# A change to a kernel

A Trainium2 kernel in raw Bass. Each change is traced through the code before it is run; then its result is given, and at the end why.

## The inputs

From the reference program:

~~~python
kernel_name = 'mk_perceiver_d1_seqx_r2_f82b91'
~~~

The reference program's inputs, by name, type and shape:

~~~text
x: float32 [16, 64, 512]
ctx_1024: float32 [16, 1601, 512]
mask_1x1xSxS2_if1: int32 [1, 1, 64, 1601]
L0_xattn_w_q: float32 [512, 512]
L0_xattn_b_q: float32 [512]
L0_xattn_w_k: float32 [512, 512]
L0_xattn_b_k: float32 [512]
L0_xattn_w_v: float32 [512, 512]
L0_xattn_b_v: float32 [512]
L0_xattn_w_o: float32 [512, 512]
L0_xattn_b_o: float32 [512]
L0_attn_wq: float32 [512, 512]
L0_attn_bq: float32 [512]
L0_attn_wk: float32 [512, 512]
L0_attn_bk: float32 [512]
L0_attn_wv: float32 [512, 512]
L0_attn_bv: float32 [512]
L0_attn_wo: float32 [512, 512]
L0_attn_bo: float32 [512]
L0_attn_rot_cos: float32 [2048, 16]
L0_attn_rot_sin: float32 [2048, 16]
L0_ffn_w_gate: float32 [2048, 512]
L0_ffn_w_up: float32 [2048, 512]
L0_ffn_w_down: float32 [512, 2048]
~~~

## The kernel

This version passes the check below. Parts that the changes do not touch are left out, as marked.

~~~python
from contextlib import ExitStack
import numpy as np
import concourse.bass as bass
import concourse.mybir as mybir
P = 128
B, S, D = 16, 64, 512
H, DK = 16, 32
S2 = 1601
FF = 2048
NC = D // DK
FFN_W = FF * D // 128
KC = D // P
ROWS = B * S
RT = ROWS // P
G = D // P
# ... lines 16 to 21 stand in the diff
TILE_COLS = [min(S2P, TILE_OFF[j] + P * TILE_CHUNKS[j]) - TILE_OFF[j] for j in range(TILES)]
TILE_MAX = max(TILE_COLS)
TILE_C0 = [sum(TILE_CHUNKS[:j]) for j in range(TILES)]
LATE_V = range(TILE_C0[-1], CH)
EARLY_K = range(0, 2)
# ... lines 27 to 32 stand in the diff
F32 = mybir.dt.float32
F32R = mybir.dt.float32r
BF16 = mybir.dt.bfloat16
I32 = mybir.dt.int32
ALU = mybir.AluOpType
ACT = mybir.ActivationFunctionType
AX = mybir.AxisListType
def chunk_rows(c):
    return min(P, S2 - P * c)
class Ring:
    def __init__(self, banks, engines):
        self.banks, self.engines = banks, engines
    def bank(self, n):
        return self.banks[n % len(self.banks)]
    def emptied(self, n):
        return sum(e == self.engines[n] for e in self.engines[:n + 1])
# ... lines 49 to 65 left out
def build(nc, x, ctx, mask, xw_q, xb_q, xw_k, xb_k, xw_v, xb_v, xw_o, xb_o,
          aw_q, ab_q, aw_k, ab_k, aw_v, ab_v, aw_o, ab_o, rot_c, rot_s,
          w_gate, w_up, w_down, out):
    with ExitStack() as whole:
        def sem(name):
            return whole.enter_context(nc.semaphore(name))
        PS = whole.enter_context(nc.psum_tensor("PS", [P, 8, BANK], F32))
        base = -(-nc.sbuf_base // 32) * 32
        size = (nc.sbuf_usable_end - base) // 32 * 32
        whole.enter_context(nc.sbuf_tensor("slab", [P, size], mybir.dt.uint8))
        base = -(-base // 32) * 32
        class Area:
            def __init__(self, start, end=size):
                self.at, self.end = start, end
            def put(self, name, shape, dt=F32):
                n = int(np.prod(shape[1:])) * (2 if dt == BF16 else 4)
                t = nc.alloc_sbuf_tensor_at(name, shape, dt, offset=base + self.at)
                self.at += -(-n // 32) * 32
                assert self.at <= self.end, (name, self.at, self.end)
                return t
# ... lines 86 to 111 stand in the diff
        w_raw = [pre.put(f"w_raw{i}", [P, KC, D]) for i in range(2)]
        stat, mv = pre.put("stat", [P, RT, 6]), pre.put("mv", [P, RT, 2])
        rt_ = [pre.put(f"rt{i}", [P, RT]) for i in range(5)]
        any_rep = pre.put("any_rep", [P, P])
# ... lines 116 to 123 stand in the diff
        rc, rs, qgain = (two.put(n, [P, 1]) for n in ("rc", "rs", "qgain"))
        rsq = two.put("rsq", [P, 2])
        st2, mv2 = two.put("st2", [P, RT, 6]), two.put("mv2", [P, RT, 2])
        r2 = [two.put(f"r2_{i}", [P, RT]) for i in range(5)]
        m2, l2 = two.put("m2", [P, 2, 8]), two.put("l2", [P, 2, 8])
        rl2 = two.put("rl2", [P, 2, H, 4])
        wsum, wtot, wmean, wscale = (two.put(n, [P, 3]) for n in ("wsum", "wtot", "wmean", "wscale"))
        am, qs, dq = (two.put(n, [P, RT]) for n in ("am", "qs", "dq"))
        dq_gate, dq_up = two.put("dq_gate", [P, RT]), two.put("dq_up", [P, RT])
# ... lines 133 to 142 stand in the diff
        k2 = late.put("k2", [P, ROWS // 4, NC])
# ... lines 144 to 157 stand in the diff
        ffn = Area(raw_a_at, raw_a_at + 4 * FFN_W)
        gated = [ffn.put(f"gated{i}", [P, FF]) for i in range(2)]
        gq = [ffn.put(f"gq{i}", [P, FF], BF16) for i in range(2)]
        gqT = [ffn.put(f"gqT{i}", [P, FF // P, P], BF16) for i in range(2)]
        w_loaded = [sem(f"w_loaded{i}") for i in range(2)]
        x_loaded = sem("x_loaded")
        small_loaded = sem("small_loaded")
        mask_loaded = sem("mask_loaded")
# ... lines 166 to 168 left out
        ln_step = sem("ln_step")
        ln_sqrt = sem("ln_sqrt")
        x_normed = sem("x_normed")
        bias_ready = sem("bias_ready")
        mask_step = sem("mask_step")
        q_ready = sem("q_ready")
        c_loaded = [sem(f"c_loaded{i}") for i in range(2)]
        hi_ready, lo_ready = sem("hi_ready"), sem("lo_ready")
# ... lines 177 to 184 stand in the diff
        pv_done = sem("pv_done")
        o_taken = sem("o_taken")
        exp_done = sem("exp_done")
        rinv_ready = sem("rinv_ready")
        prob_ready = sem("prob_ready")
        emptied = {"act": emptied_act, "dve": emptied_dve}
        SB0 = 0
# ... lines 192 to 204 stand in the diff
            else:
                prev, back = max(m for m in range(NF) if m % 3 == n), 1
            e = ring.engines[prev]
            pe.wait_ge(emptied[e], b * NE[e] + (PRE_E[e] + ring.emptied(prev) - back * NE[e]))
        def wait_fill_emptied(eng, b, n):
            e = ring.engines[n]
# ... lines 211 to 218 stand in the diff
                pe.matmul(psum, lh, rh, start=(i == 0), stop=False)
                pe.matmul(psum, lh, rl, start=False, stop=False)
                last = pe.matmul(psum, ll, rh, start=False, stop=(i == n - 1))
            return last
        def key_fill(pe, bank, j, g):
            cols = TILE_COLS[j]
            gs = slice(g * P, (g + 1) * P)
            return split_products(pe, PS[:, bank, 0:cols], [
                (wk_hi[:, k, gs], wk_lo[:, k, gs], c_hi[j % 2][:, k, 0:cols], c_lo[j % 2][:, k, 0:cols])
                for k in range(KC)])
        def value_fill(pe, bank, j, c):
            m = chunk_rows(c)
            cs = slice((c - TILE_C0[j]) * P, (c - TILE_C0[j]) * P + m)
            return split_products(pe, PS[0:m, bank, :], [
                (c_hi[j % 2][:, k, cs], c_lo[j % 2][:, k, cs], wv_hi[:, k, :], wv_lo[:, k, :])
                for k in range(KC)])
        def pe_batch(pe, b, last):
            fills = body_fills[last]
            at = {f: n for n, f in enumerate(fills)}
# ... lines 238 to 250 stand in the diff
                for q in range(4):
                    n = at[("t", p, q)]
                    wait_bank_free(pe, b, n)
                    for c in range(4 * q, min(4 * q + 4, CH)):
                        m = chunk_rows(c)
                        mm = pe.transpose(PS[0:m, ring.bank(n), (c % 4) * P:(c % 4) * P + P],
                                          prob[p % 2][:, c * P:c * P + m], ident[:, :])
                    mm.then_inc(filled, 1)
            def weigh(g, half):
                if half == 0:
                    for q in range(4):
                        wait_fill_emptied(pe, b, at[("t", 2 * g + 1, q)])
                    pe.wait_ge(o_taken, b * G + (g + 1))
                for c in (range(0, 7), range(7, CH))[half]:
                    m = chunk_rows(c)
                    for i in range(2):
                        p = 2 * g + i
                        mm = pe.matmul(PS[64 * i:64 * i + 64, OB, 0:P],
                                       v_sb[0:m, c, 64 * p:64 * p + 64], probT[p % 4][0:m, c, :],
                                       start=(c == 0), stop=(c == CH - 1))
                if half == 1:
                    mm.then_inc(pv_done, 1)
            def keys(j, groups):
                for g in groups:
                    n = at[("k", j, g)]
                    wait_bank_free(pe, b, n)
                    key_fill(pe, ring.bank(n), j, g).then_inc(filled, 1)
            def values(j, chunks):
                for c in chunks:
                    n = at[("v", j, c)]
                    wait_bank_free(pe, b, n)
                    value_fill(pe, ring.bank(n), j, c).then_inc(filled, 1)
            for j in range(TILES):
                if j:
                    pe.wait_ge(hi_ready, b * TILES + (j + 1))
                    pe.wait_ge(lo_ready, b * TILES + (j + 1))
# ... lines 287 to 298 left out
            weigh(G - 2, 1)
            if not last:
                pe.wait_ge(hi_ready, b * TILES + (TILES + 1))
                pe.wait_ge(lo_ready, b * TILES + (TILES + 1))
                keys(0, EARLY_K)
            turn(PAIRS - 1)
            if not last:
# ... lines 306 to 329 stand in the diff
                m = chunk_rows(i)
                ins = copy(eng_name, eng, v_sb[0:m, i, :], PS[0:m, ring.bank(n), :])
            else:
                if j >= 4:
                    eng.wait_ge(pv_done, b * G + j // 2)
                else:
                    eng.wait_ge(pv_done, b * G + 1)
                if i < 3:
                    dst = probT[j % 4][:, 4 * i:4 * i + 4, :].rearrange("p c n -> p (c n)")
                    src = PS[:, ring.bank(n), :]
                else:
                    m = chunk_rows(CH - 1)
                    dst, src = probT[j % 4][0:m, CH - 1, :], PS[0:m, ring.bank(n), 0:P]
                ins = copy(eng_name, eng, dst, src)
            ins.then_inc(emptied[eng_name], 1)
        def side_batch(eng_name, eng, b, last):
            fills = body_fills[last]
            at = {f: n for n, f in enumerate(fills)}
# ... lines 348 to 354 stand in the diff
                cols = TILE_COLS[jj]
                hi = c_hi[jj % 2][:, :, 0:cols]
                eng.wait_ge(tile_done_fill(b, j - 2)[0], tile_done_fill(b, j - 2)[1])
                if eng_name == "act":
                    eng.wait_ge(c_loaded[jj % 2], b * (16 * TILES // 2) + 16 * (nb * TILES // 2 + jj // 2 + 1))
                    eng.activation(hi, c_raw[jj % 2][:, :, 0:cols], ACT.Copy).then_inc(hi_ready, 1)
                else:
                    eng.wait_ge(hi_ready, b * TILES + (j + 1))
                    eng.tensor_tensor(c_lo[jj % 2][:, :, 0:cols], c_raw[jj % 2][:, :, 0:cols],
                                      hi.bitcast(F32), ALU.subtract).then_inc(lo_ready, 1)
            def tile_done_fill(b, j):
                n = at[("v", j, TILE_C0[j] + TILE_CHUNKS[j] - 1)]
                return filled, b * NF + (PRE_F + n + 1)
            def soften(p):
                if eng_name == "dve":
                    eng.wait_ge(qk_done, b * PAIRS + (p + 1))
# ... lines 371 to 377 stand in the diff
                    eng.activation(prob[p % 2][:, :], prob[p % 2][:, :], ACT.Exp, scale=-1.0,
                                   bias=nmax[:, p % 2:p % 2 + 1],
                                   accum_out=rsum[:, p % 2:p % 2 + 1]).then_inc(exp_done, 1)
            def normalise(p):
                if eng_name == "dve":
                    eng.wait_ge(exp_done, b * PAIRS + (p + 1))
                    eng.reciprocal(rinv[:, p % 2:p % 2 + 1], rsum[:, p % 2:p % 2 + 1]).then_inc(rinv_ready, 1)
                    eng.wait_ge(rinv_ready, b * PAIRS + (p + 1))
                    eng.tensor_scalar(prob[p % 2][:, :], prob[p % 2][:, :], rinv[:, p % 2:p % 2 + 1], None,
                                      ALU.mult).then_inc(prob_ready, 1)
            def take_output(g):
                if eng_name == "act":
                    eng.wait_ge(pv_done, b * G + (g + 2))
                    for i in range(4):
                        r = slice(32 * i, 32 * i + 32)
                        ins = eng.activation(featT[r, g, bass.ds(b * S, S)],
                                             PS[r, OB, 64 * (i % 2):64 * (i % 2) + 64],
                                             ACT.Identity, bias=bv_col[r, g:g + 1])
                    ins.then_inc(o_taken, 1)
# ... lines 397 to 417 left out
            take_output(G - 2)
            if not last:
                empty(lambda f: f[0] == "k" and f[1] == 0 and f[2] in EARLY_K)
            empty(lambda f: f[0] == "t" and f[1] == PAIRS - 1)
            if not last:
# ... lines 423 to 436 stand in the diff
            src = ctx[b, :, :, TILE_OFF[j]:TILE_OFF[j] + cols] if isinstance(b, int) else \
                ctx[bass.ds(b, 1), :, :, TILE_OFF[j]:TILE_OFF[j] + cols].rearrange("o p k c -> p (o k) c")
            sp.dma_start(c_raw[j % 2][:, :, 0:cols], src).then_inc(c_loaded[j % 2], 16)
        def empty_pre(name, eng, n, f):
            src = PS[:, pre_ring.bank(n), :]
            eng.wait_ge(filled, n + 1)
            if f[0] == "x":
                t = f[1]
                ins = copy(name, eng, x_nT[:, :, t * P:(t + 1) * P], src.rearrange("p (k c) -> p k c", k=KC))
            elif f[0] == "q":
                _, g, h = f
                dst = featT[:, g, h * BANK:(h + 1) * BANK]
                if name == "act":
                    eng.wait_ge(bias_ready, 1)
                    ins = eng.activation(dst, src, ACT.Identity, scale=-QSCALE, bias=bq_neg[:, g:g + 1])
                else:
                    ins = eng.tensor_scalar(dst, src, bq_col[:, g:g + 1], -QSCALE, ALU.add, ALU.mult)
# ... lines 454 to 465 stand in the diff
            def link(ins):
                n[0] += 1
                ins.then_inc(step, 1)
            dve.wait_ge(loaded, value)
            for t in range(RT):
                link(dve.bn_stats(stat[:, t, :], src[:, t, :]))
            for t in range(RT):
                dve.wait_ge(step, base + t + 1)
                ins = dve.bn_aggr(mv[:, t, :], stat[:, t, :])
            link(ins)
            dve.wait_ge(step, n[0])
            link(dve.tensor_scalar(r[0][:, :], mv[:, :, 1], EPS, None, ALU.add))
            dve.wait_ge(sqrt_sem, sqrt_value)
            link(dve.reciprocal(r[2][:, :], r[1][:, :]))
            dve.wait_ge(step, n[0])
            link(dve.tensor_tensor(r[3][:, :], r[0][:, :], r[2][:, :], ALU.mult))
            dve.wait_ge(step, n[0])
            link(dve.tensor_tensor(r[2][:, :], r[1][:, :], r[3][:, :], ALU.add))
            dve.wait_ge(step, n[0])
            link(dve.tensor_scalar(r[3][:, :], r[2][:, :], 0.5, None, ALU.mult))
            dve.wait_ge(step, n[0])
            link(dve.reciprocal(r[4][:, :], r[3][:, :]))
            dve.wait_ge(step, n[0])
            return n[0]
# ... lines 490 to 521 left out
        ring2 = Ring([0, 1, 2, 3], [f[2] for f in FILLS2])
        FILLS3 = [("o", t, "act") for t in range(RT)] + [("z", t, "dve") for t in range(RT)] \
            + [("x", t, "act") for t in range(RT)]
        for t in range(RT + 1):
            if t < RT:
                FILLS3 += [(w, (t, n), e) for n in range(FF // BANK) for w, e in (("gate", "act"), ("up", "dve"))]
            if t >= 1:
                FILLS3 += [("g", (t - 1, n), "act") for n in range(2)] + [("down", t - 1, "dve")]
        ring3 = Ring([4, 5, 6, 7], [f[2] for f in FILLS3])
# ... lines 531 to 536 stand in the diff
                if n >= len(r.banks):
                    prev = n - len(r.banks)
                    pe.wait_ge(em[r.engines[prev]], r.emptied(prev))
            def chunks4(psum, lhs, rhs):
                for k in range(KC):
                    mm = pe.matmul(psum, lhs(k), rhs(k), start=(k == 0), stop=(k == KC - 1))
                return mm
            pe.wait_ge(o_taken, B * G + 1)
            for n, (kind, t, _) in enumerate(FILLS2):
                ring_wait(ring2, emptied2, n)
                bank = PS[:, ring2.bank(n), :]
                rows = slice(t * P, (t + 1) * P)
                if kind == "y":
                    if t == 0:
                        pe.wait_ge(aw_loaded["xo"], 16)
                    mm = chunks4(bank, lambda k: featT[:, k, rows], lambda k: aw["xo"][:, k, :])
                elif kind == "h":
                    pe.wait_ge(h_ready, t + 1)
                    for k in range(KC):
                        mm = pe.transpose(bank[:, k * P:(k + 1) * P], h_sb[:, t, k * P:(k + 1) * P], ident[:, :])
                elif kind == "v":
# ... lines 558 to 560 left out
                    mm = chunks4(bank, lambda k: featT[:, k, rows], lambda k: aw["v"][:, k, :])
                else:
                    if t == 0:
                        pe.wait_ge(aw_loaded[kind], 16)
                    for half in range(2):
                        c = 2 * t + half
                        for k in range(KC):
                            for j in range(4):
                                mm = pe.matmul(bank[32 * j:32 * j + 32, half * 256:half * 256 + 256],
# ... lines 570 to 572 left out
                mm.then_inc(filled2, 1)
            pe.wait_ge(emptied2["act"], ring2.engines.count("act"))
            pe.wait_ge(emptied2["dve"], ring2.engines.count("dve"))
            for st in range(STEPS + 2):
                if st < STEPS:
# ... lines 578 to 581 left out
                    for hh in range(2):
                        for i in range(2):
                            at = ((2 * u + i) * H + 2 * hp + hh) * 4
                            mm = pe.matmul(PS[64 * i:64 * i + 64, 4 + st % 2, hh * 256:hh * 256 + 256],
# ... lines 586 to 589 left out
                if 1 <= st <= STEPS:
# ... lines 591 to 595 left out
                    for q in range(4):
                        mm = pe.transpose(PS[:, 6 + t % 2, q * P:(q + 1) * P], src[:, q * P:(q + 1) * P], ident[:, :])
# ... lines 598 to 660 left out
        def act_tail(act):
            act.wait_ge(ln2_step, RT + 2)
            act.activation(r2[1][:, :], r2[0][:, :], ACT.Sqrt).then_inc(ln2_sqrt, 1)
            for n, (kind, t, e) in enumerate(FILLS2):
# ... lines 665 to 670 left out
                if kind == "h":
                    ins = act.activation(featT[:, :, t * P:(t + 1) * P], src.rearrange("p (k c) -> p k c", k=KC), ACT.Copy)
                else:
                    for half in range(2):
                        c = 2 * t + half
                        ins = act.activation(q2[:, :, c], src[:, half * 256:half * 256 + 256], ACT.Identity,
                                             scale=qgain[:, 0:1], bias=bq_s[:, c:c + 1])
                ins.then_inc(emptied2["act"], 1)
            def scale_weights(i, raw):
                act.wait_ge(wmean_step, 2 * i + 2)
                for q in range(4):
                    part = slice(q * FF, (q + 1) * FF)
                    act.activation(raw[:, part], raw[:, part], ACT.Copy, scale=wscale[:, i:i + 1],
                                   bias=MAGIC).then_inc(w_scaled, 1)
# ... lines 685 to 700 left out
            for n, (kind, t, e) in enumerate(FILLS3):
# ... lines 702 to 708 left out
                if kind == "o":
                    ins = act.activation(featT[:, :, t * P:(t + 1) * P], src.rearrange("p (k c) -> p k c", k=KC), ACT.Copy)
                elif kind == "x":
                    ins = act.activation(hqT[:, :, t * P:(t + 1) * P],
                                         src.bitcast(BF16)[:, 0:D].rearrange("p (k c) -> p k c", k=KC), ACT.Copy)
                elif kind == "gate":
# ... lines 715 to 717 left out
                    ins = act.activation(gated[t % 2][:, i * BANK:(i + 1) * BANK], src, ACT.Silu,
                                         scale=dq_gate[:, t:t + 1])
                else:
                    t, i = t
                    ins = act.activation(gqT[t % 2][:, 8 * i:8 * i + 8, :].rearrange("p c r -> p (c r)"),
                                         src.bitcast(BF16), ACT.Copy)
# ... lines 724 to 729 stand in the diff
            for t in range(RT):
                pool.wait_ge(h_ready, t + 1)
                pool.tensor_tensor(x_res[:, t, :], x_res[:, t, :], bias_rep["o"][:, :], ALU.add).then_inc(o_added, 1)
            def total(i):
                pool.wait_ge(wsum_ready, i + 1)
                pool.partition_all_reduce(wtot[:, i:i + 1], wsum[:, i:i + 1], P,
                                          bass.bass_isa.ReduceOp.add).then_inc(wtot_ready, 1)
            pool.wait_ge(quarter_ready, 1)
            pool.wait_ge(emptied2["dve"], ring2.engines.count("dve"))
            k2v = k2[:, :, :].rearrange("p (b h r) c -> p b h (r c)", b=4, h=H)
            for st in range(STEPS):
# ... lines 741 to 743 left out
                for j in range(4):
                    ins = pool.tensor_scalar(kd[st % 2][:, :, :, j, :], k2v[:, 2 * u:2 * u + 2, 2 * hp:2 * hp + 2, :],
                                             quarter[:, j:j + 1], 0.0, ALU.mult, ALU.add)
                ins.then_inc(kd_ready, 1)
                if st in TOTAL_STEPS:
                    total(TOTAL_STEPS.index(st))
        def dve_tail(dve):
            for n, (kind, t, e) in enumerate(FILLS2):
                if kind == "h" and t == 0:
                    dve.tensor_reduce(quarter[:, :], ident[:, :].rearrange("p (j c) -> p j c", j=4), AX.X,
                                      ALU.add).then_inc(quarter_ready, 1)
                    layernorm_stats(dve, x_res, emptied2["dve"], RT, st2, mv2, r2, ln2_step, ln2_sqrt, 1, 0)
                    for i in range(RT):
                        dve.tensor_scalar(h_sb[:, i, :], x_res[:, i, :], mv2[:, i, 0:1], r2[4][:, i:i + 1],
                                          ALU.subtract, ALU.mult).then_inc(h_ready, 1)
                    dve.tensor_tensor(rsq[:, 0:1], rc[:, :], rc[:, :], ALU.mult).then_inc(gain_step, 1)
                    dve.tensor_tensor(rsq[:, 1:2], rs[:, :], rs[:, :], ALU.mult).then_inc(gain_step, 1)
                    dve.wait_ge(gain_step, 2)
                    dve.tensor_scalar(qgain[:, :], rsq[:, 0:1], rsq[:, 1:2], QSCALE, ALU.add,
                                      ALU.mult).then_inc(gain_step, 1)
                    dve.wait_ge(gain_step, 3)
                    dve.tensor_scalar(bq_s[:, :], bq_c[:, :], qgain[:, 0:1], None, ALU.mult).then_inc(gain_step, 1)
# ... lines 766 to 768 left out
                if kind == "y":
                    dve.wait_ge(xo_added, t + 1)
                    dve.wait_ge(filled2, n + 1)
                    ins = dve.tensor_tensor(x_res[:, t, :], src, x_res[:, t, :], ALU.add)
                elif kind == "v":
# ... lines 774 to 776 left out
                    ins = dve.tensor_tensor(vst[t % 2][:, :], src, bias_rep["v"][:, :], ALU.add)
                else:
                    dve.wait_ge(filled2, n + 1)
                    for half in range(2):
                        c = 2 * t + half
                        ins = dve.tensor_scalar(k2[:, :, c], src[:, half * 256:half * 256 + 256],
# ... lines 783 to 850 left out
            for n, (kind, t, e) in enumerate(FILLS3):
# ... lines 852 to 880 left out
                if kind == "z":
                    dve.wait_ge(o_added, t + 1)
                    dve.wait_ge(filled3, n + 1)
                    dve.tensor_tensor(x_res[:, t, :], src, x_res[:, t, :], ALU.add).then_inc(emptied3["dve"], 1)
                elif kind == "up":
# ... lines 886 to 889 left out
                    dve.scalar_tensor_tensor(out=g, in0=src, scalar=dq_up[:, t:t + 1], in1=g, op0=ALU.mult,
                                             op1=ALU.mult).then_inc(emptied3["dve"], 1)
                    if i == FF // BANK - 1:
# ... lines 893 to 900 left out
                        dve.tensor_scalar(dq2[:, t:t + 1], am2[:, t:t + 1], wmean[:, 2:3], 1.0 / 127.0, ALU.mult,
                                          ALU.mult).then_inc(gquant_step, 1)
                        dve.wait_ge(gquant_step, 4 * t + 4)
                        dve.tensor_scalar(qs2[:, t:t + 1], qs2[:, t:t + 1], 127.0, None, ALU.mult).then_inc(grounded, 1)
                        dve.wait_ge(grounded, 2 * t + 1)
                        dve.tensor_scalar(row, row, qs2[:, t:t + 1], MAGIC, ALU.mult, ALU.add).then_inc(grounded, 1)
# ... lines 907 to 909 left out
                        dve.tensor_scalar(gq[t % 2][:, :], row, -MAGIC, 127.0, ALU.add,
                                          ALU.min).then_inc(gquantised, 1)
                else:
                    dve.wait_ge(filled3, n + 1)
# ... lines 914 to 926 stand in the diff
                sp.wait_ge(emptied2["dve"], ring2.emptied(at2[("v", t)]))
                sp.dma_start(v_rows[t], vst[t % 2][:, :]).then_inc(v_stored[t % 2], 16)
            for i in range(2):
                sp.wait_ge(v_stored[i], 16 * RT // 2)
            v_keys = v_scratch.rearrange("r d -> (r d)").rearrange("(jj par bh t d) -> jj par t bh d",
                                                                   jj=2, par=2, t=S, d=DK)
            for jj in range(2):
                for par in range(2):
                    sp.dma_start(v2[64 * par:64 * par + 64, jj, :, :, :].rearrange("p b h d -> p (b h) d"),
                                 v_keys[jj, par]).then_inc(v2_loaded, 16)
            sp.wait_ge(filled2, len(FILLS2))
            sp.dma_start(raw_up[:, :], w_up).then_inc(raw_loaded[1], 16)
            sp.wait_ge(tern_ready, 1)
            sp.dma_start(raw_a[:, :], w_down).then_inc(raw_loaded[2], 16)
            out_rows = out.rearrange("(t p) d -> t p d", p=P)
            for t in range(RT):
                sp.wait_ge(emptied3["dve"], ring3.emptied(at3[("down", t)]))
                sp.dma_start(out_rows[t], x_res[:, t, :]).then_inc(stored, 16)
            sp.wait_ge(stored, 16 * RT)
        block = whole.enter_context(nc.Block())
        @block.sync
        def _(sp):
            weights = [xw_k, xw_v, xw_q]
# ... lines 950 to 968 stand in the diff
            batch(B - 1, True)
            sync_tail(sp)
        @block.gpsimd
        def _(pool):
            pool.memset(ident[:, :], 0.0).then_inc(ident_zero, 1)
            pool.wait_ge(ident_zero, 1)
# ... lines 975 to 981 stand in the diff
            def w_high(i, dst):
                act.wait_ge(w_loaded[i], 16)
                act.activation(dst[:, :, :], w_raw[i][:, :, :], ACT.Copy).then_inc(w_hi_ready, 1)
            def first_tile(j):
                act.wait_ge(c_loaded[j], 16)
                act.activation(c_hi[j][:, :, 0:TILE_COLS[j]], c_raw[j][:, :, 0:TILE_COLS[j]],
                               ACT.Copy).then_inc(hi_ready, 1)
            w_high(0, wk_hi)
            first_tile(0)
            w_high(1, wv_hi)
            act.wait_ge(ln_step, RT + 2)
# ... lines 993 to 999 stand in the diff
            with act.Fori(0, B - 1) as b:
                side_batch("act", act, b, False)
            side_batch("act", act, B - 1, True)
            act_tail(act)
        @block.vector
        def _(dve):
            def w_low(i, dst, hi):
                dve.wait_ge(w_hi_ready, i + 1)
                dve.tensor_tensor(dst[:, :, :], w_raw[i][:, :, :], hi[:, :, :].bitcast(F32),
                                  ALU.subtract).then_inc(w_lo_ready, 1)
            def first_tile(j):
                dve.wait_ge(hi_ready, j + 1)
                dve.tensor_tensor(c_lo[j][:, :, 0:TILE_COLS[j]], c_raw[j][:, :, 0:TILE_COLS[j]],
                                  c_hi[j][:, :, 0:TILE_COLS[j]].bitcast(F32), ALU.subtract).then_inc(lo_ready, 1)
# ... lines 1014 to 1031 stand in the diff
            dve.wait_ge(ones_ready, 1)
            dve.tensor_scalar(any_rep[:, :], any_rep[:, :], any_key[:, 0:1], None, ALU.mult).then_inc(capped, 1)
            for n, f in enumerate(PRE_FILLS):
# ... lines 1035 to 1044 stand in the diff
            dve_tail(dve)
        @block.tensor
        def _(pe):
            pe.wait_ge(consts_ready, 1)
            for n, f in enumerate(PRE_FILLS):
                if n >= 3:
                    e = pre_ring.engines[n - 3]
                    pe.wait_ge(emptied[e], pre_ring.emptied(n - 3))
                bank = pre_ring.bank(n)
                if f[0] == "x":
                    t = f[1]
                    pe.wait_ge(x_normed, t + 1)
                    for k in range(KC):
                        mm = pe.transpose(PS[:, bank, k * P:(k + 1) * P], x_n[:, t, k * P:(k + 1) * P], ident[:, :])
                    mm.then_inc(filled, 1)
                elif f[0] == "q":
# ... lines 1061 to 1065 left out
                    for k in range(KC):
                        mm = pe.matmul(PS[:, bank, :], w_raw[0][:, k, g * P:(g + 1) * P],
                                       x_nT[:, k, h * BANK:(h + 1) * BANK], start=(k == 0), stop=(k == KC - 1))
                    mm.then_inc(filled, 1)
                else:
                    pe.wait_ge(w_hi_ready, 1)
                    pe.wait_ge(w_lo_ready, 1)
                    pe.wait_ge(hi_ready, 1)
                    pe.wait_ge(lo_ready, 1)
                    key_fill(pe, bank, 0, f[2]).then_inc(filled, 1)
            pe.wait_ge(capped, 1)
            pe.matmul(PS[:, OB, 0:S], any_rep[0:S, :], ident[0:S, 0:S], start=True, stop=True).then_inc(pv_done, 1)
# ... lines 1078 to 1125 left out
~~~

## The check

Each version is built for the chip and then run in the instruction-level simulator with its race detector on. The run must end, and the outputs must be finite and agree with the reference within bounds. A version can fail by a data race, a semaphore race, a deadlock, NaN or inf, wrong values, a read of memory that it has not written, or a refusal by the build. The simulator fills memory that was never written with NaN and refuses most reads of bytes that still belong to an earlier tile.

## Change 1, to the kernel above

~~~diff
--- before.py
+++ after.py
@@ -16,6 +16,9 @@
 PAIRS = H // 2
 CH = -(-S2 // P)
 S2P = S2 + S2 % 2
+SB = 4
+SW = -(-S2P // (2 * SB)) * 2
+S2W = SB * SW
 TILE_CHUNKS = [3, 3, 3, 4]
 TILES = len(TILE_CHUNKS)
 TILE_OFF = [P * sum(TILE_CHUNKS[:j]) for j in range(TILES)]
@@ -27,6 +30,7 @@
 BANK = 512
 BIG = 3.0e38
 MASKED = 1.0e9
+PADDED = 4.0e9
 EPS = 1e-5
 QSCALE = float(DK) ** -0.5
 MAGIC = 1.5 * 2.0 ** 23
@@ -86,26 +90,30 @@
         fixed = Area(0)
         ident = fixed.put("ident", [P, P])
         featT = fixed.put("featT", [P, KC, ROWS])
+        x_res_at = fixed.at
         x_res = fixed.put("x_res", [P, RT, D])
+        key_weights = Area(x_res_at, fixed.at)
+        wk_hi, wk_lo = (key_weights.put(n, [P, KC, D], F32R) for n in ("wk_hi", "wk_lo"))
         one = Area(fixed.at)
-        wk_hi, wk_lo = one.put("wk_hi", [P, KC, D], F32R), one.put("wk_lo", [P, KC, D], F32R)
         wv_hi, wv_lo = one.put("wv_hi", [P, KC, D], F32R), one.put("wv_lo", [P, KC, D], F32R)
+        c_at = one.at
         c_raw = [one.put(f"c_raw{i}", [P, KC, TILE_MAX]) for i in range(2)]
         c_hi = [one.put(f"c_hi{i}", [P, KC, TILE_MAX], F32R) for i in range(2)]
-        c_lo = [one.put(f"c_lo{i}", [P, KC, TILE_MAX], F32R) for i in range(2)]
+        low = Area(c_at)
+        c_lo = [low.put(f"c_lo{i}", [P, KC, TILE_MAX], F32R) for i in range(2)]
         after_tiles = one.at
-        kT = one.put("kT", [P, G, S2])
+        kT_hi, kT_lo = one.put("kT_hi", [P, G, S2W], F32R), one.put("kT_lo", [P, G, S2W], F32R)
         v_at = one.at
         v_sb = one.put("v_sb", [P, CH, D])
-        nmask = one.put("nmask", [P, S2])
+        nmask = one.put("nmask", [P, S2W])
         any_key = one.put("any_key", [P, 1])
         row_on = one.put("row_on", [P, S])
-        qblk = one.put("qblk", [P, PAIRS, P])
+        qblk_hi, qblk_lo = one.put("qblk_hi", [P, PAIRS, P], F32R), one.put("qblk_lo", [P, PAIRS, P], F32R)
         tick = one.put("tick", [P, 1])
         nmax, rsum, rinv = (one.put(n, [P, 2]) for n in ("nmax", "rsum", "rinv"))
         bk_col, bv_col, bq_col, bq_neg = (one.put(n, [P, G]) for n in ("bk_col", "bv_col", "bq_col", "bq_neg"))
         prob_at = one.at
-        prob = [one.put(f"prob{i}", [P, S2]) for i in range(2)]
+        prob = [one.put(f"prob{i}", [P, S2W]) for i in range(2)]
         probT = [one.put(f"probT{i}", [P, CH, P]) for i in range(4)]
         pre = Area(prob_at)
         x_n = pre.put("x_n", [P, RT, D])
@@ -116,8 +124,6 @@
         x_nT = Area(v_at).put("x_nT", [P, KC, ROWS])
         two = Area(fixed.at, after_tiles)
         aw = {n: two.put("aw_" + n, [P, KC, D]) for n in ("xo", "v", "q", "k")}
-        aw_out_at = two.at
-        aw_out = two.put("aw_out", [P, KC, D])
         bias_at = two.at
         bias_rep = {n: two.put("bias_" + n, [P, D]) for n in ("xo", "v", "o")}
         bq_c, bk_c, bq_s = (two.put(n, [P, NC]) for n in ("bq_c", "bk_c", "bq_s"))
@@ -133,10 +139,14 @@
         am2, qs2, dq2 = (two.put(n, [P, RT]) for n in ("am2", "qs2", "dq2"))
         quarter = two.put("quarter", [P, 4])
         ident_b = two.put("ident_b", [P, P], BF16)
-        v2_at = two.at
-        v2 = two.put("v2", [P, 2, 4, H, DK])
-        kd = [two.put(f"kd{i}", [P, 2, 2, 4, S]) for i in range(2)]
+        vst_at = two.at
+        vst = [two.put(f"vst{i}", [P, D]) for i in range(2)]
         late = Area(after_tiles)
+        aw_out_at = late.at
+        aw_out = late.put("aw_out", [P, KC, D])
+        v2_at = late.at
+        v2 = late.put("v2", [P, 2, 4, H, DK])
+        kd = [late.put(f"kd{i}", [P, 2, 2, 4, S]) for i in range(2)]
         h_sb = late.put("h_sb", [P, RT, D])
         q2_at = late.at
         q2 = late.put("q2", [P, ROWS // 4, NC])
@@ -144,14 +154,12 @@
         raw_a_at = late.at
         raw_a = late.put("raw_a", [P, FFN_W])
         tern_gate = late.put("tern_gate", [P, FFN_W], BF16)
-        vst_at = late.at
-        vst = [late.put(f"vst{i}", [P, D]) for i in range(2)]
         p2 = [Area(bias_at + i * 4 * D).put(f"p2_{i}", [P, 8, S]) for i in range(2)]
         pT2 = [Area(vst_at + i * 4 * D).put(f"pT2_{i}", [P, 4, P]) for i in range(2)]
-        raw_up = Area(fixed.at, aw_out_at).put("raw_up", [P, FFN_W])
+        raw_up = Area(fixed.at, bias_at).put("raw_up", [P, FFN_W])
         terns = Area(q2_at, raw_a_at)
         tern_up, tern_down = terns.put("tern_up", [P, FFN_W], BF16), terns.put("tern_down", [P, FFN_W], BF16)
-        hqT = Area(aw_out_at, bias_at).put("hqT", [P, KC, ROWS], BF16)
+        hqT = Area(aw_out_at, v2_at).put("hqT", [P, KC, ROWS], BF16)
         small = Area(v2_at)
         q_tmp = [small.put(f"q_tmp{i}", [P, D]) for i in range(2)]
         hq = [small.put(f"hq{i}", [P, D], BF16) for i in range(2)]
@@ -177,8 +185,11 @@
         tile_done = sem("tile_done")
         filled = sem("filled")
         emptied_act, emptied_dve = sem("emptied_act"), sem("emptied_dve")
+        key_hi_ready = sem("key_hi_ready")
         qblk_zero = sem("qblk_zero")
+        pads_ready = sem("pads_ready")
         ones_ready = sem("ones_ready")
+        spread_step = sem("spread_step")
         qblk_ready = sem("qblk_ready")
         qk_done = sem("qk_done")
         capped = sem("capped")
@@ -192,13 +203,16 @@
         OB = 7
         PRE_FILLS = [("x", t) for t in range(RT)] + [("q", g, h) for g in range(G) for h in range(2)] \
             + [("k", 0, g) for g in range(G)]
-        pre_ring = Ring([4, 5, 6], ["act" if n % 2 == 0 else "dve" for n in range(len(PRE_FILLS))])
+        pre_ring = Ring([4, 5, 6], ["dve" if f[0] == "k" else "act" if n % 2 == 0 else "dve"
+                                    for n, f in enumerate(PRE_FILLS)])
         body_fills = {last: batch_fills(last) for last in (False, True)}
         NF = len(body_fills[False])
-        ring = Ring([4, 5, 6], ["act" if n % 2 == 0 else "dve" for n in range(NF)])
+        ring = Ring([4, 5, 6], ["dve" if f[0] == "k" else "act" if n % 2 == 0 else "dve"
+                                for n, f in enumerate(body_fills[False])])
         NE = {e: ring.engines.count(e) for e in ("act", "dve")}
         PRE_E = {e: pre_ring.engines.count(e) for e in ("act", "dve")}
         PRE_F = len(PRE_FILLS)
+        PRE_K, NK = G, TILES * G
         def wait_bank_free(pe, b, n):
             if n >= 3:
                 prev, back = n - 3, 0
@@ -211,8 +225,10 @@
             eng.wait_ge(emptied[e], b * NE[e] + (PRE_E[e] + ring.emptied(n)))
         def wait_filled(eng, b, n):
             eng.wait_ge(filled, b * NF + (PRE_F + n + 1))
+        def by_bank(t):
+            return t[:, :].rearrange("p (n c) -> p n c", n=SB)
         def scores_of(p):
-            return PS[:, SB0:SB0 + 4, :].rearrange("p n c -> p (n c)")[:, 0:S2]
+            return PS[:, SB0:SB0 + SB, 0:SW]
         def split_products(pe, psum, pairs):
             n = len(pairs)
             for i, (lh, ll, rh, rl) in enumerate(pairs):
@@ -238,13 +254,12 @@
             def scores(p):
                 if p == 0:
                     pe.wait_ge(qblk_ready, b + 1)
-                    for g in range(G):
-                        wait_fill_emptied(pe, b, at[("k", TILES - 1, g)])
+                    wait_fill_emptied(pe, b, at[("k", TILES - 1, G - 1)])
                 pe.wait_ge(capped, b * PAIRS + (p + 1))
-                for q in range(4):
-                    w = min(BANK, S2 - q * BANK)
-                    mm = pe.matmul(PS[:, SB0 + q, 0:w], qblk[:, p, :],
-                                   kT[:, p // 2, q * BANK:q * BANK + w], start=True, stop=True)
+                for q in range(SB):
+                    keys_of = slice(q * SW, (q + 1) * SW)
+                    mm = split_products(pe, PS[:, SB0 + q, 0:SW], [
+                        (qblk_hi[:, p, :], qblk_lo[:, p, :], kT_hi[:, p // 2, keys_of], kT_lo[:, p // 2, keys_of])])
                 mm.then_inc(qk_done, 1)
             def turn(p):
                 pe.wait_ge(prob_ready, b * PAIRS + (p + 1))
@@ -306,24 +321,32 @@
                 keys(0, range(EARLY_K[-1] + 1, G))
             weigh(G - 1, 0)
             weigh(G - 1, 1)
-        def empty_key(eng_name, eng, b, n, j, g):
-            off = TILE_OFF[j]
-            w = min(TILE_COLS[j], S2 - off)
-            src, dst = PS[:, ring.bank(n), 0:w], kT[:, g, off:off + w]
+        def empty_key(eng_name, eng, src, j, g):
+            cols = slice(TILE_OFF[j], TILE_OFF[j] + TILE_COLS[j])
+            hi, lo = kT_hi[:, g, cols], kT_lo[:, g, cols]
+            src = src[:, 0:TILE_COLS[j]]
             if eng_name == "act":
-                return eng.activation(dst, src, ACT.Identity, bias=bk_col[:, g:g + 1])
-            return eng.tensor_scalar(dst, src, bk_col[:, g:g + 1], None, ALU.add)
+                return eng.activation(hi, src, ACT.Identity, bias=bk_col[:, g:g + 1])
+            return eng.scalar_tensor_tensor(out=lo, in0=src, scalar=bk_col[:, g:g + 1], in1=hi.bitcast(F32),
+                                            op0=ALU.add, op1=ALU.subtract)
         def copy(eng_name, eng, dst, src):
             if eng_name == "act":
                 return eng.activation(dst, src, ACT.Copy)
             return eng.tensor_copy(dst, src)
+        def fills_before_key(n):
+            return sum(f[0] == "k" for f in body_fills[False][:n])
         def empty_fill(eng_name, eng, b, n, fill):
             kind, j, i = fill
             wait_filled(eng, b, n)
             if kind == "k":
                 if j == 0:
                     eng.wait_ge(qk_done, b * PAIRS + PAIRS)
-                ins = empty_key(eng_name, eng, b, n, j, i)
+                key = PRE_K + 1 + fills_before_key(n)
+                if eng_name == "act":
+                    empty_key(eng_name, eng, PS[:, ring.bank(n), :], j, i).then_inc(key_hi_ready, 1)
+                    return
+                eng.wait_ge(key_hi_ready, b * NK + key)
+                ins = empty_key(eng_name, eng, PS[:, ring.bank(n), :], j, i)
             elif kind == "v":
                 if j == 0:
                     eng.wait_ge(pv_done, b * G + 1)
@@ -348,7 +371,7 @@
             value_fills = [("v", TILES - 1, c) for c in LATE_V]
             def empty(which):
                 for n, f in enumerate(fills):
-                    if ring.engines[n] == eng_name and which(f):
+                    if (ring.engines[n] == eng_name or f[0] == "k") and which(f):
                         empty_fill(eng_name, eng, b, n, f)
             def split(j):
                 jj, nb = j % TILES, j // TILES
@@ -371,7 +394,7 @@
                     if p >= 2:
                         wait_filled(eng, b, at[("t", p - 2, 3)])
                     eng.memset(tick[:, :], 0.0)
-                    eng.tensor_tensor_reduce(prob[p % 2][:, :], scores_of(p), nmask[:, :], 1.0, BIG,
+                    eng.tensor_tensor_reduce(by_bank(prob[p % 2]), scores_of(p), by_bank(nmask), 1.0, BIG,
                                              ALU.add, ALU.min, nmax[:, p % 2:p % 2 + 1]).then_inc(capped, 1)
                 else:
                     eng.wait_ge(capped, b * PAIRS + (p + 2))
@@ -423,14 +446,24 @@
                 empty(lambda f: f[0] == "k" and f[1] == 0 and f[2] not in EARLY_K)
                 split(TILES + 1)
                 if eng_name == "dve":
-                    spread_q(eng, b + 1)
+                    spread_q(eng, b + 1, b * 2 + 2)
             take_output(G - 1)
-        def spread_q(dve, b):
+        def spread_q(dve, b, count):
+            q_b = featT[:, :, bass.ds(b * S, S)]
+            dve.tensor_tensor(q_b, q_b, row_on[:, :].unsqueeze(1).to_broadcast([P, G, S]),
+                              ALU.mult).then_inc(spread_step, 1)
+            def block(t, i):
+                return t[32 * i:32 * i + 32, :, :].rearrange("p (g t) c -> p g t c", t=2)[
+                    :, :, i // 2, 64 * (i % 2):64 * (i % 2) + 64]
+            dve.wait_ge(spread_step, count + 1)
+            dve.memset(tick[:, :], 0.0)
             for i in range(4):
-                r = slice(32 * i, 32 * i + 32)
-                dst = qblk[r, :, :].rearrange("p (g t) c -> p g t c", t=2)[:, :, i // 2, 64 * (i % 2):64 * (i % 2) + 64]
-                ins = dve.tensor_tensor(dst, featT[r, :, bass.ds(b * S, S)],
-                                        row_on[r, :].unsqueeze(1).to_broadcast([32, G, S]), ALU.mult)
+                ins = dve.tensor_copy(block(qblk_hi, i), featT[32 * i:32 * i + 32, :, bass.ds(b * S, S)])
+            ins.then_inc(spread_step, 1)
+            dve.wait_ge(spread_step, count + 2)
+            for i in range(4):
+                ins = dve.tensor_tensor(block(qblk_lo, i), featT[32 * i:32 * i + 32, :, bass.ds(b * S, S)],
+                                        block(qblk_hi, i).bitcast(F32), ALU.subtract)
             ins.then_inc(qblk_ready, 1)
         def load_tile(sp, b, j):
             cols = TILE_COLS[j]
@@ -454,12 +487,10 @@
             else:
                 if name == "act":
                     eng.wait_ge(small_loaded, 48)
-                w = TILE_COLS[0]
-                g = f[2]
-                if name == "act":
-                    ins = eng.activation(kT[:, g, 0:w], src[:, 0:w], ACT.Identity, bias=bk_col[:, g:g + 1])
-                else:
-                    ins = eng.tensor_scalar(kT[:, g, 0:w], src[:, 0:w], bk_col[:, g:g + 1], None, ALU.add)
+                    empty_key(name, eng, src, 0, f[2]).then_inc(key_hi_ready, 1)
+                    return
+                eng.wait_ge(key_hi_ready, f[2] + 1)
+                ins = empty_key(name, eng, src, 0, f[2])
             ins.then_inc(emptied[name], 1)
         def layernorm_stats(dve, src, loaded, value, stat, mv, r, step, sqrt_sem, sqrt_value, base):
             n = [base]
@@ -531,6 +562,7 @@
         at2 = {f[:2]: n for n, f in enumerate(FILLS2)}
         at3 = {f[:2]: n for n, f in enumerate(FILLS3)}
         V_READ = (B - 1) * NF + PRE_F + 1 + body_fills[True].index(("v", TILES - 1, CH - 1))
+        K_READ = (B - 1) * NF + PRE_F + 1 + body_fills[True].index(("k", TILES - 1, G - 1))
         STEPS = 2 * PAIRS
         def pe_tail(pe):
             def ring_wait(r, em, n):
@@ -724,6 +756,7 @@
                 ins.then_inc(emptied3["act"], 1)
         def pool_tail(pool):
             pool.wait_ge(aw_loaded["small"], SMALLS * 16)
+            pool.wait_ge(x_loaded, 32)
             for t in range(RT):
                 pool.tensor_tensor(x_res[:, t, :], x_res[:, t, :], bias_rep["xo"][:, :], ALU.add).then_inc(xo_added, 1)
             pool.tensor_copy(ident_b[:, :], ident[:, :]).then_inc(ident_b_ready, 1)
@@ -914,13 +947,15 @@
                     dve.scalar_tensor_tensor(out=x_res[:, t, :], in0=src, scalar=dq2[:, t:t + 1],
                                              in1=x_res[:, t, :], op0=ALU.mult, op1=ALU.add).then_inc(emptied3["dve"], 1)
         def sync_tail(sp):
+            sp.wait_ge(filled, K_READ)
+            sp.dma_start(x_res[:, :, :], x.rearrange("(t p) d -> p t d", p=P)).then_inc(x_loaded, 16)
             sp.wait_ge(filled, V_READ)
             for name, src in (("xo", xw_o), ("v", aw_v), ("q", aw_q), ("k", aw_k)):
                 sp.dma_start(aw[name][:, :, :], src).then_inc(aw_loaded[name], 16)
             for dst, src in SMALL_LOADS:
                 sp.dma_start(dst[:, :], src).then_inc(aw_loaded["small"], 16)
+            sp.wait_ge(o_taken, B * G + 1)
             sp.dma_start(aw_out[:, :, :], aw_o).then_inc(aw_loaded["o"], 16)
-            sp.wait_ge(o_taken, B * G + 1)
             sp.dma_start(raw_a[:, :], w_gate).then_inc(raw_loaded[0], 16)
             v_rows = v_scratch.rearrange("(t p) d -> t p d", p=P)
             for t in range(RT):
@@ -950,19 +985,20 @@
             sp.dma_start(w_raw[0][:, :, :], xw_k).then_inc(w_loaded[0], 16)
             load_tile(sp, 0, 0)
             sp.dma_start(w_raw[1][:, :, :], xw_v).then_inc(w_loaded[1], 16)
-            sp.dma_start(x_res[:, :, :], x.rearrange("(t p) d -> p t d", p=P)).then_inc(x_loaded, 16)
+            sp.dma_start(x_n[:, :, :], x.rearrange("(t p) d -> p t d", p=P)).then_inc(x_loaded, 16)
             for dst, src in ((bk_col, xb_k), (bv_col, xb_v), (bq_col, xb_q)):
                 sp.dma_start(dst[:, :], src).then_inc(small_loaded, 16)
             for half in range(2):
-                sp.dma_start(nmask[64 * half:64 * half + 64, :].bitcast(I32), mask).then_inc(mask_loaded, 16)
+                sp.dma_start(nmask[64 * half:64 * half + 64, 0:S2].bitcast(I32), mask).then_inc(mask_loaded, 16)
             load_tile(sp, 0, 1)
             sp.wait_ge(w_lo_ready, 1)
             sp.wait_ge(w_hi_ready, 1)
             sp.dma_start(w_raw[0][:, :, :], xw_q).then_inc(w_loaded[0], 16)
             def batch(b, last):
+                fills = body_fills[last]
                 for j in range(2, TILES if last else TILES + 2):
-                    sp.wait_ge(hi_ready, b * TILES + (j - 1))
-                    sp.wait_ge(lo_ready, b * TILES + (j - 1))
+                    end = fills.index(("v", j - 2, TILE_C0[j - 2] + TILE_CHUNKS[j - 2] - 1))
+                    sp.wait_ge(filled, b * NF + (PRE_F + end + 1))
                     load_tile(sp, b + j // TILES, j % TILES)
             with sp.Fori(0, B - 1) as b:
                 batch(b, False)
@@ -975,7 +1011,11 @@
             pool.affine_select(out=ident[:, :], in_=ident[:, :], compare_op=ALU.not_equal, fill=1.0,
                                base=0, pattern=[[-1, P]], channel_multiplier=1).then_inc(consts_ready, 1)
             pool.memset(any_rep[:, :], 1.0).then_inc(ones_ready, 1)
-            pool.memset(qblk[:, :, :], 0.0).then_inc(qblk_zero, 1)
+            pool.memset(qblk_hi[:, :, :].bitcast(F32), 0.0)
+            pool.memset(qblk_lo[:, :, :].bitcast(F32), 0.0).then_inc(qblk_zero, 1)
+            pool.memset(kT_hi[:, :, S2P:S2W].bitcast(F32), 0.0)
+            pool.memset(kT_lo[:, :, S2P:S2W].bitcast(F32), 0.0)
+            pool.memset(nmask[:, S2:S2W], PADDED).then_inc(pads_ready, 1)
             pool_tail(pool)
         @block.scalar
         def _(act):
@@ -993,7 +1033,7 @@
             act.activation(rt_[1][:, :], rt_[0][:, :], ACT.Sqrt).then_inc(ln_sqrt, 1)
             first_tile(1)
             for n, f in enumerate(PRE_FILLS):
-                if pre_ring.engines[n] == "act":
+                if pre_ring.engines[n] == "act" or f[0] == "k":
                     empty_pre("act", act, n, f)
             act.wait_ge(pv_done, 1)
             act.activation(row_on[:, :], PS[:, OB, 0:S], ACT.Copy).then_inc(o_taken, 1)
@@ -1014,18 +1054,18 @@
             w_low(0, wk_lo, wk_hi)
             first_tile(0)
             w_low(1, wv_lo, wv_hi)
-            steps = layernorm_stats(dve, x_res, x_loaded, 16, stat, mv, rt_, ln_step, ln_sqrt, 1, 0)
+            layernorm_stats(dve, x_n, x_loaded, 16, stat, mv, rt_, ln_step, ln_sqrt, 1, 0)
             for t in range(RT):
-                dve.tensor_scalar(x_n[:, t, :], x_res[:, t, :], mv[:, t, 0:1], rt_[4][:, t:t + 1],
+                dve.tensor_scalar(x_n[:, t, :], x_n[:, t, :], mv[:, t, 0:1], rt_[4][:, t:t + 1],
                                   ALU.subtract, ALU.mult).then_inc(x_normed, 1)
             first_tile(1)
             dve.wait_ge(small_loaded, 48)
             dve.tensor_scalar(bq_neg[:, :], bq_col[:, :], -QSCALE, None, ALU.mult).then_inc(bias_ready, 1)
             dve.wait_ge(mask_loaded, 32)
-            dve.tensor_scalar(nmask[:, :], nmask[:, :].bitcast(I32), 0.0, MASKED, ALU.is_equal,
+            dve.tensor_scalar(nmask[:, 0:S2], nmask[:, 0:S2].bitcast(I32), 0.0, MASKED, ALU.is_equal,
                               ALU.mult).then_inc(mask_step, 1)
             dve.wait_ge(mask_step, 1)
-            dve.tensor_reduce(any_key[:, :], nmask[:, :], AX.X, ALU.min).then_inc(mask_step, 1)
+            dve.tensor_reduce(any_key[:, :], nmask[:, 0:S2], AX.X, ALU.min).then_inc(mask_step, 1)
             dve.wait_ge(mask_step, 2)
             dve.tensor_scalar(any_key[:, :], any_key[:, :], 0.0, None, ALU.is_equal).then_inc(mask_step, 1)
             dve.wait_ge(mask_step, 3)
@@ -1035,10 +1075,11 @@
                 if pre_ring.engines[n] == "dve":
                     empty_pre("dve", dve, n, f)
             dve.wait_ge(qblk_zero, 1)
+            dve.wait_ge(pads_ready, 1)
             dve.wait_ge(emptied_act, PRE_E["act"])
             dve.wait_ge(emptied_dve, PRE_E["dve"])
             dve.wait_ge(o_taken, 1)
-            spread_q(dve, 0)
+            spread_q(dve, 0, 0)
             with dve.Fori(0, B - 1) as b:
                 side_batch("dve", dve, b, False)
             side_batch("dve", dve, B - 1, True)
~~~

### Trace

1. Hunks in order.
 - Constants: `SB`, `SW`, `S2W`, and `PADDED`.
 - Layout: wk moves onto `x_res`; `c_lo` onto `c_raw`; `kT` and `qblk` split hi/lo; `nmask` and `prob` widen; `aw_out`, `v2`, `kd` move to `late`; `vst` moves to `two`; `raw_up` and `hqT` get new bounds.
 - Semaphores `key_hi_ready`, `pads_ready`, `spread_step`.
 - Rings: key fills counted as "dve"; `PRE_K`, `NK`.
 - Scores: banks 0-3, 402 columns each, three products.
 - Key emptying by ACT, then DVE.
 - Capping through `by_bank`; `spread_q` in three stages.
 - Tail: `K_READ`, second x load, `aw_out` load later.
 - Sync: x goes to `x_n`; tile loads wait on `filled`. Pool pads. Pre-phase on `x_n`; `nmask` sliced.

2. Shapes. S2P=1602, SW=ceil(1602/8)*2=402, S2W=1608. Tile offsets are 0, 384, 768, 1152 and widths 384, 384, 384, 450. The last tile writes kT columns up to 1602, and Pool zeroes 1602:1608. 402 fp32 fit one 512-column bank.

3. Space, in bytes. ident 512, featT 16384, x_res 16384: 33280. wk_hi and wk_lo take exactly 16384 inside x_res. wv brings 49664, c_raw (2x7200) 64064, c_hi 78464 = `after_tiles`. kT pair 2x25728: 129920. v_sb: 156544. nmask 6432: 162976. any_key and row_on: 163264. qblk pair: 171456. Small items 256: 171712. prob 12864: 184576. probT 26624: 211200. The old layout ended at 212064 and passed, so this fits.

4. `two` runs 33280 to 78464. aw ends at 66048 (`bias_at`), biases at 72192, the statistics and scalars through `dq_up` at 73856, am2/qs2/dq2 at 73952, quarter 73984, ident_b 74240, vst 78336. That is 128 bytes inside the end. `raw_up` needs 32768 and has 66048-33280=32768. `late`: aw_out 86656, v2 103040, kd 111232, h_sb 127616, q2 144000, k2 160384, raw_a 193152, tern_gate 209536. hqT needs 8192 and has 8192; the terns need 32768 and have 32768. All asserts hold.

5. Does `c_lo` over `c_raw` lose data? DVE subtracts in place with identical patterns after `eng.wait_ge(hi_ready, ...)`, so ACT has read c_raw. The next DMA into that buffer must follow PE's reads: `sp.wait_ge(filled, b * NF + (PRE_F + end + 1))`. For j=2 this is ("v",0,2), for j=4 ("v",2,8), for j=5 ("v",3,12). Tile 0's keys come before its values in PE order, and matmuls complete in program order. `split` already waited for the same fill before using the tile, so the load adds latency but no cycle. Loads on one `c_loaded` are separated by full consumption.

6. Key hand-over. PRE_FILLS has 8 x, 8 q, 4 k: PRE_E act 8, dve 12. ACT writes `hi` and increments `key_hi_ready`; DVE waits `f[2] + 1`, writes `lo` and increments emptied. In the body, DVE waits b*16+5+k for the k-th key. Batch 0's first key waits 5, after 4 pre increments; the last waits 20; batch 1 starts at 21. ACT and DVE read the same bank one after the other, so no collision arises there. PE waits on DVE only, which has waited on ACT.

7. Does the non-alternating ring break `wait_bank_free` at a batch edge? NF=16+13+32=61. Final fills 55-58 are t7, 59 and 60 are keys. In batch 0, n=0 has prev 60, dve: wait 12, so every pre key is emptied. n=1 has prev 58, act: wait 8, though pre fill 19 used that bank under dve; the earlier wait of 12 in PE's own stream covers it. n=2 has prev 59: dve 11, also covered. In later batches the waits name the true previous users.

8. Last batch: the list lacks keys 53 and 54, so t7 takes 53-56 with engines dve, dve, dve, act. PE and both emptiers read the same `ring.engines[n]`, so counts agree, and weigh(G-1) still waits on both engines. All keys of the last batch lie in the common prefix, so `fills_before_key` is right. `batch_fills` itself is left out; the printed PE order supports this common prefix.

9. Scores wait only for ("k",3,3). DVE is strict FIFO and each key waited for ACT's hi, so all tiles are covered. Overwriting kT for the next batch still waits `qk_done, b * PAIRS + PAIRS` on both engines.

10. Products: hi*hi, hi*lo, lo*hi accumulate in one bank with start only on the first. kT_lo is (src+bias)-hi, with one PSUM input and one SBUF input, which the Trainium skill's PSUM page permits on VectorE. SW and offsets are even. The F32R zeros are written through a F32 view; zero is exact either way. Whether the builder objects to a F32 view as producer of an F32R operand, the Trainium skill does not say.

11. Pads: `nmask[:, S2:S2W]` is 4e9. A row fully masked has scores near 1e9, since row_on zeroes its q; exp(1e9-4e9) is 0, so rsum counts only real keys. Column 1601 holds a key from the padded tile and is under the pad mask too. `any_key` reduces only 0:S2. The pads are read first after DVE's `wait_ge(pads_ready, 1)`. That increment sits on the third memset of its group; each Q7 core is FIFO, so completion on all eight cores covers the earlier two.

12. `spread_q`: call 0 waits 1 and 2; the call in batch b has count 2b+2 and waits 2b+3, 2b+4, matching two increments per call. It scales featT columns of b+1 in place, while ACT's `take_output` writes columns of b. qblk's earlier readers are done, because DVE's tile-0 key empties waited for all qk_done. Copy and subtract use 32-partition blocks with both inputs in one quadrant.

13. `by_bank` gives [P,4,402] for prob, nmask and `PS[:, 0:4, 0:402]`; shapes match, 3-D patterns. PE's next scores wait `capped`.

14. x path: `x_n` is loaded, measured, then normalised in place after `layernorm_stats` waits its last step. `steps` has no printed reader. wk occupies x_res until ("k",3,3) of batch 15; SP waits `K_READ` before reloading x, and Pool waits `x_loaded` 32 before adding.

15. Tail aliases. aw_out and v2 lie on kT_hi and are written only after `o_taken, B * G + 1`, which follows all scores. kd and h_sb lie on kT_hi/kT_lo behind filled2 chains. vst lies on c_hi[1], last read by V_READ. raw_up overwrites aw only after all FILLS2. The pT2-over-vst and hqT-over-aw_out pairs keep their earlier relation; some of their waits are left out.

16. Weighing: no fault follows from the printed lines. The riskiest new access is the DMA into `c_raw`, now also c_lo's bytes; it is closed by SP's wait on the last value fill of tile j-2. What remains open is a builder rule on F32R operands and their F32 memsets. The forecast is a pass.

Verdict before the run: it passes the check (chance of passing: 80 in 100).

### Result

The version passed the check.

## Why change 1 passed

A near version failed with a data race:

~~~text
RaceCondition: Single-core race (core 0)
READ(c_lo0_60) without proper synchronization with prior op WRITE(c_raw0_56) that updates c_loaded0 to 32, but this READ only waited on c_loaded0 >= 16. The prior op is SDMA packets on HWDGE queue of SP (qSPDynamicHW) engines 0,1,2,3,4,5,6,7,8,9,10,11,12,13,14,15 (#11 on engine 0).
[cut]
~~~

From that version to this one:

~~~diff
--- before.py
+++ after.py
@@ -996,7 +996,8 @@
             sp.dma_start(w_raw[0][:, :, :], xw_q).then_inc(w_loaded[0], 16)
             def batch(b, last):
+                fills = body_fills[last]
                 for j in range(2, TILES if last else TILES + 2):
-                    sp.wait_ge(hi_ready, b * TILES + (j - 1))
-                    sp.wait_ge(lo_ready, b * TILES + (j - 1))
+                    end = fills.index(("v", j - 2, TILE_C0[j - 2] + TILE_CHUNKS[j - 2] - 1))
+                    sp.wait_ge(filled, b * NF + (PRE_F + end + 1))
                     load_tile(sp, b + j // TILES, j % TILES)
             with sp.Fori(0, B - 1) as b:
~~~

`low = Area(c_at)` puts `c_lo[i]` on the bytes of `c_raw[i]`: each is 7200 bytes, in the same order. In the passing kernel they were separate, so after `hi_ready` and `lo_ready` nothing needed the raw tile and SP could reload it. Now DVE's subtraction leaves the low part there, and PE reads it through the tile's last value fill.

The near version kept the waits on `hi_ready` and `lo_ready` before `load_tile`. They show only that the split has finished. Its message names the pair: READ(c_lo0_60) against WRITE(c_raw0_56), the DMA that raises `c_loaded0` to 32, while the read was ordered only after the first load (16). The message does not name the reader's engine; it is likely PE, since `key_fill` and `value_fill` are the printed readers of `c_lo`.

This version computes `end` as the index of the last value fill of tile j - 2 and waits `filled` for b * NF + (PRE_F + end + 1). The increment sits on that fill's last matmul, after the tile's key fills. The Trainium skill's TensorE page says matmuls complete in program order, so every read of the tile is finished. ACT's `split` waits for the same fill before it waits for the load, so the wait closes no cycle.

The deciding rule, that a DMA may not overwrite bytes another engine still reads, comes from the message together with the aliasing in the code.

The trace in hindsight. Step 5 decided it: it asked whether c_lo over c_raw loses data, and closed that with the wait on `filled` for ("v",0,2), ("v",2,8) and ("v",3,12), exactly the lines that differ from the near version.

Recounted: 211200 bytes against the old 212064, `bias_at` 66048, NF 61, pre-phase counts 8 and 12, key waits 5 to 20.

Step 10's doubt about F32 views as producers of F32R operands is settled for these memsets in this build and simulator, not for a chip. Step 8 rested on a left-out `batch_fills`, and step 15 partly on left-out tail waits; both said so. The result contradicts neither.

To carry over. When a derived buffer is laid over its own source, check that the DMA refilling the source waits for the last reader of the derived data, not merely for the instruction that produced it.
